# A change to a kernel

A Trainium2 kernel in raw Bass. Each change is traced through the code before it is run; then its result is given, and at the end why.

## The inputs

From the reference program:

~~~python
kernel_name = 'mk_seq_preln_d1_jaxref_r8_412ad1'
_drawn_inputs = setup_inputs
def setup_inputs(seed: int=0):
    np.random.seed(seed)
    _w = jnp.asarray
    def _L0_attn_setup():
        import jax, jax.numpy as jnp
        import numpy as np
        HIDDEN = 256
        N_HEADS = 16
        HEAD_DIM = HIDDEN // N_HEADS
        def rotate_half(x):
            x1, x2 = jnp.split(x, 2, axis=-1)
            return jnp.concatenate([-x2, x1], axis=-1)
        key = jax.random.key(seed)
        k0, k1, k2, k3, k4 = jax.random.split(key, 5)
        B, S = (1, 256)
        scale = 1.0 / np.sqrt(HIDDEN)
        return {'hidden_states': jax.random.normal(k0, (B, S, HIDDEN), dtype=jnp.float32), 'Wq': jax.random.normal(k1, (HIDDEN, HIDDEN), dtype=jnp.float32) * scale, 'Wk': jax.random.normal(k2, (HIDDEN, HIDDEN), dtype=jnp.float32) * scale, 'Wv': jax.random.normal(k3, (HIDDEN, HIDDEN), dtype=jnp.float32) * scale, 'Wo': jax.random.normal(k4, (HIDDEN, HIDDEN), dtype=jnp.float32) * scale, 'gate': jnp.zeros((1, N_HEADS, 1, 1), dtype=jnp.float32)}
    _L0_attn_in = _L0_attn_setup()
    def _L0_ffn_setup():
        import jax, jax.numpy as jnp
        import numpy as np
        B, S, H, F, E, K = (2, 128, 256, 688, 8, 2)
        key = jax.random.key(seed)
        k0, k1, k2, k3, k4 = jax.random.split(key, 5)
        x = jax.random.normal(k0, (B, S, H), dtype=jnp.float32)
        router_w = jax.random.normal(k1, (E, H), dtype=jnp.float32) * 0.02
        gate_w = jax.random.normal(k2, (E, F, H), dtype=jnp.float32) * 0.02
        up_w = jax.random.normal(k3, (E, F, H), dtype=jnp.float32) * 0.02
        down_w = jax.random.normal(k4, (E, H, F), dtype=jnp.float32) * 0.02
        return {'x': x, 'router_w': router_w, 'gate_w': gate_w, 'up_w': up_w, 'down_w': down_w}
    _L0_ffn_in = _L0_ffn_setup()
    _d = {'L0_attn_hidden_states': _L0_attn_in['hidden_states'], 'L0_attn_Wq': _L0_attn_in['Wq'], 'L0_attn_Wk': _L0_attn_in['Wk'], 'L0_attn_Wv': _L0_attn_in['Wv'], 'L0_attn_Wo': _L0_attn_in['Wo'], 'L0_attn_gate': _L0_attn_in['gate'], 'L0_ffn_router_w': _L0_ffn_in['router_w'], 'L0_ffn_gate_w': _L0_ffn_in['gate_w'], 'L0_ffn_up_w': _L0_ffn_in['up_w'], 'L0_ffn_down_w': _L0_ffn_in['down_w']}
    _x0 = _d['L0_attn_hidden_states']
    _d['L0_attn_hidden_states'] = jax.random.normal(jax.random.fold_in(jax.random.key(seed), 1), (1, 1024, 256), dtype=_x0.dtype)
    del _x0
    return _d
def setup_inputs(seed=0):
    import zlib
    import numpy as np
    out = dict(_drawn_inputs(seed))
    spreads = {'L0_attn_gate': (0.0, 0.8)}
    factors = {'L0_ffn_router_w': 3.276,
     'L0_ffn_gate_w': 2.879,
     'L0_ffn_up_w': 2.855,
     'L0_ffn_down_w': 2.86}
    for name, (base, spread) in spreads.items():
        noise = np.random.default_rng([zlib.crc32(name.encode()), seed]).standard_normal(out[name].shape)
        drawn = base * np.exp(spread * noise) if base else spread * noise
        out[name] = jnp.asarray(drawn.astype(out[name].dtype))
    for name, factor in factors.items():
        out[name] = (out[name] * factor).astype(out[name].dtype)
    return out
~~~

## The kernel

This version passes the check below. Parts that the changes do not touch are left out, as marked.

~~~python
import math
from contextlib import ExitStack
import concourse.bass as bass
from concourse import mybir
from concourse.alu_op_type import AluOpType as ALU
import numpy as np
ACT = mybir.ActivationFunctionType
F32, BF16, U32, I32 = mybir.dt.float32, mybir.dt.bfloat16, mybir.dt.uint32, mybir.dt.int32
AX = mybir.AxisListType
P = 128
T, H, NH = 1024, 256, 16
HD = H // NH
TT, HB = T // P, H // P
HALF = T // 2
# ... lines 15 to 27 left out
MORE = (T - CAP + P - 1) // P
NMORE = 16
NSLOT = (E * T) + P
ROW = H + 3
EPS = 1e-5
NQ = NH // 4
UNITS = 2 * NQ
STEPS = 32
GROUPS = 6
QPART = [0, 0, 1, 1, 0, 2]
KPART = [0, 1, 0, 1, 2, 0]
# ... lines 39 to 44 stand in the diff
C_PAD = C_COUNT + NMORE
C_TOK = C_PAD + 1
C_LIST = C_TOK + TT
NCONST = C_LIST + E
def constants():
# ... lines 50 to 52 left out
    c[:, C_MASK:C_MASK + P] = (p // (4 * HD) * 4 + p % 4)[:, None] == p[None] // HD
# ... lines 54 to 59 left out
    c[:, C_PAD] = T + p
    c[:, C_TOK:C_TOK + TT] = np.arange(TT) * P + p[:, None]
# ... lines 62 to 66 left out
def block_kernel(nc, x_d, w_d, rope_d, const_d, gate_d, router_d, gu_d, dn_d, out_d):
    ctx = ExitStack()
    with ctx:
        WORDS = 53200
        mem = ctx.enter_context(nc.sbuf_tensor("mem", [P, WORDS], F32))
        psum = ctx.enter_context(nc.psum_tensor("psum", [P, 8, 512], F32))
        def words(at, *shape, dt=F32, parts=P):
            n = int(np.prod(shape))
            v = mem[0:parts, at:at + (n if dt != BF16 else n // 2)]
            if dt != F32:
                v = v.bitcast(dt)
            names = "abcd"[:len(shape)]
            if len(shape) > 1:
                v = v.rearrange(f"p ({' '.join(names)}) -> p {' '.join(names)}",
                                **dict(zip(names, shape)))
            return v
        G = 0
        gu = words(G, E, HB, 2 * F)
        xn = words(G, TT, H)
        kfeat_tok = words(G, TT, H)
# ... lines 87 to 93 stand in the diff
        parts = words(G + 11776, 2, 3, HB, T, dt=BF16)
        tmp = words(G + 17920, 4, HALF)
        exp_k = words(G + 17920, HB, T)
        resid_3 = words(G + 4096, HB, HALF)
        kfeat = words(G + 19968, HB, T)
        lin_raw = words(G + 17920, HB * TT, P + 8)
        lin_r = words(G + 20608, HB * TT, 8)
        lin_g = words(G + 20736, HB * TT, 8)
        late = G + (E - 1) * HB * 2 * F
        osb = words(late, 2, HALF)
        combT = words(late + 1024, HB, HALF)
        xn2T = words(late + 1024, HB, HALF)
        A = E * HB * 2 * F
        dn = words(A, len(FB), E, H)
        kst = words(A, NQ, 4, T, dt=BF16)
        qst = words(A + 8192, 4, 4, HALF, dt=BF16)
        w_turned = words(A + 11264, 2, HB, H)
        max_ones = mem[SROWS:SROWS + 2, A:A + 2 * NQ * T]
# ... lines 112 to 115 left out
        tmp_odd = words(A + 14336, 4, HALF)
        exp_q = words(A + 14336, HB, T)
        at = [A + 16384]
        def keep(*shape, dt=F32, parts=P):
            n = int(np.prod(shape))
            n = n if dt != BF16 else (n + 1) // 2
            v = words(at[0], *shape, dt=dt, parts=parts)
            at[0] += n
            return v
        x = keep(TT, H)
        b_v = at[0]
        v = keep(TT, HB, P + 8)
        vst = keep(2, TT, 4, 32)
        lin = keep(TT, H)
        b_end = at[0]
        comb = keep(4, H)
        wo = keep(HB, H)
        const = keep(NCONST)
        xn2 = keep(4, K, ROW)
        state = keep(HB, P + 8)
# ... lines 136 to 141 stand in the diff
        omg = keep(NH)
        half_c = keep(TT)
        den_r = keep(4, 4)
        den_g = keep(4, 4)
# ... lines 146 to 154 left out
        chosen = keep(TT, E, dt=BF16)
        tri_b = keep(P, dt=BF16)
        ones_b = keep(P, dt=BF16)
# ... lines 158 to 188 left out
        at[0] = b_v
# ... lines 190 to 195 left out
        ident = const[:, C_ID:C_ID + P]
        xg_d = nc.dram_tensor("xg_d", [NSLOT, ROW], F32).ap()
        sum_d = nc.dram_tensor("sum_d", [T + P, H], F32).ap()
        def sem(name):
            return ctx.enter_context(nc.semaphore(name))
        x_in = [sem(f"x_in{i}") for i in range(4)]
        w_in = [sem(f"w_in{i}") for i in range(3)]
        rope_in, ident_in, const_in, gate_in, wo_in, router_in = (sem(n) for n in
# ... lines 204 to 220 stand in the diff
        k0_in, k_in, q_in = sem("k0_in"), sem("k_in"), sem("q_in")
        sc_ps, max_ready, mhl_ready, mT_ready, mrow_in = (sem(n) for n in
            ("sc_ps", "max_ready", "mhl_ready", "mT_ready", "mrow_in"))
        sct_ps, exp_ready, av_ps, osb_ready, v_staged = (sem(n) for n in
            ("sct_ps", "exp_ready", "av_ps", "osb_ready", "v_staged"))
        oT_ps, oT_read = sem("oT_ps"), sem("oT_read")
        combT_ps, combT_ready, wo_ps, x2_ready, xn2_ready, xn2T_ps, xn2T_ready = (sem(n) for n in
            ("combT_ps", "combT_ready", "wo_ps", "x2_ready", "xn2_ready", "xn2T_ps", "xn2T_ready"))
        lg_ps, lg_read, top_ready, pexp_ready, chosen_ready, rank_ps = (sem(n) for n in
            ("lg_ps", "lg_read", "top_ready", "pexp_ready", "chosen_ready", "rank_ps"))
        slot_ready, more_ready = sem("slot_ready"), sem("more_ready")
        more_in, more_x_ps, more_x, more_gu, more_silu, more_hid, more_h_ps, more_h, more_y, more_yt, more_taken, more_added, more_done = (
            sem(n) for n in ("more_in", "more_x_ps", "more_x", "more_gu", "more_silu", "more_hid", "more_h_ps", "more_h",
                             "more_y", "more_yt", "more_taken", "more_added", "more_done"))
        more_again = sem("more_again")
        sum_init, scattered = sem("sum_init"), [sem("scattered0"), sem("scattered1")]
        gu_in, dn_in = sem("gu_in"), sem("dn_in")
        xg_in = [sem("xg_in0"), sem("xg_in1")]
        xgT_ps, xgT_ready, gu_ps, silu_ready, hid_ready = (sem(n) for n in
            ("xgT_ps", "xgT_ready", "gu_ps", "silu_ready", "hid_ready"))
# ... lines 241 to 247 stand in the diff
        cols = lambda hf: slice(hf * HALF, (hf + 1) * HALF)
        ALL = STEPS * UNITS
        def attention(eng, steps):
            for t in range(PEEL):
                steps(0, t)
            with eng.Fori(0, NQ // 2) as i:
                for t in range(PEEL, 2 * STEPS + PEEL):
                    steps(i, t)
            for t in range(PEEL, NQ * STEPS):
                steps(NQ // 2, t)
# ... lines 258 to 264 stand in the diff
        LAST = STEPS * (UNITS - 1)
        FIRST_X = ALL - 14
        TURN, RETURN = 9, 15
        def has_seven(n):
            u, r = n // STEPS, n % STEPS
            return n >= PEEL and n < NQ * STEPS + TURN - 2 and (r >= RETURN or r < TURN - 2)
# ... lines 271 to 274 left out
        def score_bank(n, t):
            if isinstance(n, int):
                return n % 4 if n >= TAIL else RING[n]
            assert all(RING[k + t] == RING[t + 2 * STEPS] for k in range(0, NQ // 2 * 2 * STEPS, 2 * STEPS)), t
# ... lines 279 to 313 left out
            return 2 * i + t // STEPS, t % STEPS, 2 * STEPS * i + t
        block = ctx.enter_context(nc.Block())
        @block.sync
# ... lines 317 to 326 stand in the diff
                p = qd % 2 * 4 * HD
                return parts[p:p + 4 * HD, w, part, qd // 2, c]
            def k_group(g, qd, c, done):
                sp.dma_start(kst[g * HD:(g + 1) * HD, qd, :, c], quad_rows(0, KPART[g], qd, c)).then_inc(done, 16)
# ... lines 331 to 343 stand in the diff
            def q_stack(qd, hf, sl):
                for g in range(GROUPS):
                    q_group(g, qd, hf, sl)
            def max_rows(u, sl):
                sp.wait_ge(mT_ready, u + 1)
                dst = qst[SROWS:SROWS + 2, sl].rearrange("p j (k b q) -> p (j k) b q", b=4, q=32)
                for b in range(4):
                    sp.dma_start(dst[:, :, b], mT[32 * b:32 * b + 32]).then_inc(mrow_in, 16)
            def stacks(qd):
                k_stack(qd)
                sp.wait_ge(k_in, 16 * GROUPS * qd)
                sp.wait_ge(q_in, 16 * GROUPS * qd)
                q_stack(qd, 0, qd)
# ... lines 357 to 365 stand in the diff
            for u in range(1, NQ + 1):
                sp.wait_ge(exp_ready, STEPS * u)
                sp.wait_ge(q_in, 16 * GROUPS * (u + 3))
                q_stack(u - 1, 1, (u + 3) % 4)
                max_rows(u + 1, (u + 1) % 4)
            for u in (UNITS - 2, UNITS - 1):
                max_rows(u, u % 4)
# ... lines 373 to 376 left out
            def load_xg(t):
                kind, e = TILES[t]
                if kind == "M":
                    for j in range(PER):
                        row = (PER * e + j) * T + 2 * P
# ... lines 382 to 386 left out
            sp.dma_start(sum_d[T:], x[:, 0]).then_inc(sum_init, 16)
# ... lines 388 to 398 left out
            def copy_out():
                sp.dma_start(out_v.rearrange("(p n) h -> p (n h)", p=P),
                             sum_d[0:T].rearrange("(p n) h -> p (n h)", p=P)).then_inc(out_done, 16)
# ... lines 402 to 408 left out
            with sp.If(some):
                sp.wait_ge(more_again, 16 * ENDS)
                with sp.Fori(0, NMORE) as i:
                    with sp.If_lt(sp.to_reg(i), more):
                        row = sp.value_load(row_i[0:1, bass.ts(i, 1)], min_val=0, max_val=E * T)
# ... lines 414 to 416 left out
                copy_out()
                sp.wait_ge(out_done, 32)
        @block.gpsimd
# ... lines 420 to 435 stand in the diff
                nc.gpsimd.tensor_copy(vst[:, sl, :, :, 0:HD], src).then_inc(v_staged, 1)
# ... lines 437 to 450 stand in the diff
                pool.wait_ge(hi_ready[1], i + 1)
                nc.gpsimd.tensor_tensor(RESID_1[i], (kT, qT)[w][:, 1, cols(hf)], parts[:, w, 0, 1, cols(hf)],
                                        ALU.subtract).then_inc(res_ready[1], 1)
            for i in range(3):
                w, hf = QK_IDX[i]
                pool.wait_ge(mid_ready[1], i + 1)
                nc.gpsimd.tensor_tensor(parts[:, w, 2, 1, cols(hf)], RESID_1[i], parts[:, w, 1, 1, cols(hf)],
                                        ALU.subtract).then_inc(lo_ready[1], 1)
# ... lines 459 to 473 stand in the diff
                                    ALU.subtract).then_inc(lo_ready[2], 1)
            for i, (lo, hi) in enumerate(((0, 8), (8, 16))):
                pool.wait_ge(lin_inv, 1)
                src, g = lin_raw[:, lo:hi], slice(lo, hi)
                nc.gpsimd.tensor_tensor(lin_g[:, g].rearrange("p (n b) h -> p n (b h)", b=HB),
                                        lin_r[:, g].rearrange("p (n b) h -> p n (b h)", b=HB),
                                        gate.unsqueeze(1).to_broadcast([P, (hi - lo) // HB, NH]),
                                        ALU.mult).then_inc(pool_step, 1)
                pool.wait_ge(pool_step, i + 1)
                nc.gpsimd.tensor_tensor(lin.rearrange("p n (b h c) -> p (n b) h c", b=HB, c=HD)[:, g],
                                        src[:, :, 0:P].rearrange("p g (h c) -> p g h c", c=HD),
                                        lin_g[:, g].unsqueeze(3).to_broadcast([P, hi - lo, 8, HD]),
                                        ALU.mult).then_inc(lin_scaled, 1)
            pool.wait_ge(lin_ps, len(LIN))
            def load_gate_up(e):
                pool.wait_ge(mrow_in, 64 * (e + 2))
                if e == NQ:
                    pool.wait_ge(q_in, 16 * GROUPS * UNITS)
# ... lines 492 to 525 left out
            def add_rows(t, k, to, done):
                pool.indirect_dma_start(
                    out=to, out_offset=bass.IndirectOffsetOnAxis(ap=token_y[:, t, k:k + 1], axis=0),
                    in_=yt[:, t % NY if t < NT else NY], in_offset=None, compute_op=ALU.add).then_inc(done, 16)
# ... lines 530 to 554 left out
            with pool.If(some):
# ... lines 556 to 560 left out
                with pool.Fori(0, NMORE) as i:
                    with pool.If_lt(pool.to_reg(i), more):
                        pool.wait_ge(more_yt, i + 1)
                        pool.sem_inc(more_taken, 1)
# ... lines 565 to 585 stand in the diff
            def mid_part(i, b, src):
                w, hf = QK_IDX[i]
                return nc.scalar.copy(parts[:, w, 1, b, cols(hf)], src)
            def v_copy(j):
# ... lines 590 to 626 stand in the diff
            for j in range(len(LIN)):
                act.wait_ge(lin_ps, j + 1)
                g0, m = LIN[j][0], len(LIN[j])
                nc.scalar.copy(lin_raw[:, g0:g0 + m],
                               psum[:, LIN_BANK[j], 0:m * LW].rearrange("p (g c) -> p g c", g=m)).then_inc(lin_ready, 1)
            def turned_copy(hf, n):
                if n < 2:
                    act.wait_ge(combT_ps, 2 * hf + n + 1)
                    nc.scalar.copy(combT[:, n], psum[:, bank(hf, n)]).then_inc(combT_ready, 1)
                else:
                    act.wait_ge(xn2T_ps, 2 * hf + n - 1)
                    nc.scalar.copy(xn2T[:, n - 2], psum[:, bank(hf, n + 2)]).then_inc(xn2T_ready, 1)
            def osb_copy(u, par):
                act.wait_ge(av_ps, 8 * u + 8)
                act.wait_ge(lin_scaled, 2)
                nc.scalar.copy(osb[:, par], psum[:, 6]).then_inc(osb_ready, 1)
            def steps(i, t):
# ... lines 644 to 647 left out
                nc.scalar.activation(prob[:, t % 8], psum[:, score_bank(n, t)], ACT.Exp,
                                     scale=HD ** -0.5).then_inc(exp_ready, 1)
# ... lines 650 to 655 left out
            act.wait_ge(lo_ready[1], 3)
# ... lines 657 to 693 left out
        def _(dve):
            V = nc.vector
            chain = [0]
            def link(ins):
# ... lines 698 to 739 stand in the diff
            def rotated(i, b):
                w, hf = QK_IDX[i]
                m = (tmp, tmp_odd)[i % 2]
                return V.tensor_tensor((kT, qT)[w][:, b, cols(hf)], m[:, 2 * b], m[:, 2 * b + 1],
                                       ALU.add if b else ALU.subtract)
            def first_turn(i):
                dve.wait_ge(qk_ps, i + 1)
                link(turns(i, 0))
            def rest(i):
                w, hf = QK_IDX[i]
                dve.wait_ge(hi_ready[0], i + 1)
                V.tensor_tensor(resid[:, i % 2, 0], (kT, qT)[w][:, 0, cols(hf)], parts[:, w, 0, 0, cols(hf)],
                                ALU.subtract).then_inc(res_ready[0], 1)
            def low_part(i):
                w, hf = QK_IDX[i]
                dve.wait_ge(mid_ready[0], i + 1)
                V.tensor_tensor(parts[:, w, 2, 0, cols(hf)], resid[:, i % 2, 0], parts[:, w, 1, 0, cols(hf)],
                                ALU.subtract).then_inc(lo_ready[0], 1)
            def other(i):
                dve.wait_ge(rope_mul, i + 1)
                rotated(i, 1).then_inc(rope_k1, 1)
            first_turn(0)
# ... lines 762 to 767 stand in the diff
            turns(1, 1).then_inc(rope_mul, 1)
            rest(1)
# ... lines 770 to 780 stand in the diff
            def score_side(i, t):
                u, s, _ = place(i, t)
                par, k, pair = t // STEPS % 2, s // 2, STEPS * i + t // 2
# ... lines 784 to 786 left out
                if s == STEPS - 1:
# ... lines 788 to 790 left out
                    V.tensor_tensor(mhl[:, 1], mx[:, par], mhl[:, 0], ALU.subtract).then_inc(mhl_ready, 1)
# ... lines 792 to 794 left out
            def mask_state():
                dve.wait_ge(st_ps, 4)
                src = psum[:, 4, 0:HB * LW].rearrange("p (b c) -> p b c", b=HB)
                mask = const[:, C_MASK:C_MASK + P]
                V.tensor_tensor(state[:, :, 0:P], src[:, :, 0:P], mask.unsqueeze(1).to_broadcast([P, HB, P]), ALU.mult)
                V.tensor_tensor(state[:, :, P:], src[:, :, P:], mask[:, 0:P:HD].unsqueeze(1).to_broadcast([P, HB, 8]),
# ... lines 801 to 807 stand in the diff
                dve.wait_ge(oT_ps, u + 1)
                V.reciprocal(den_r, o[:, :, :, HD]).then_inc(oT_read, 1)
                dve.wait_ge(oT_read, 4 * u + 1)
                om = omg.rearrange("p (q j) -> p q j", q=NQ)[:, qd]
                V.tensor_tensor(den_g, den_r, om.unsqueeze(1).to_broadcast([P, 4, 4]), ALU.mult).then_inc(oT_read, 1)
                dve.wait_ge(oT_read, 4 * u + 2)
                dst = comb.rearrange("p n (q c) -> p q n c", q=NQ)[:, qd]
                V.tensor_tensor(dst.rearrange("p n (j c) -> p n j c", c=HD), o[:, :, :, 0:HD],
                                den_g.unsqueeze(3).to_broadcast([P, 4, 4, HD]), ALU.mult).then_inc(oT_read, 1)
                dve.wait_ge(oT_read, 4 * u + 3)
                dve.wait_ge(lin_scaled, 2)
                src = lin[:, 4 * hf:4 * hf + 4].rearrange("p n (q c) -> p q n c", q=NQ)[:, qd]
                V.tensor_tensor(dst, dst, src, ALU.add).then_inc(oT_read, 1)
            def add_x(hf, n):
                dve.wait_ge(wo_ps, 2 * hf + n + 1)
                c = slice(4 * hf + 2 * n, 4 * hf + 2 * n + 2)
                V.tensor_tensor(x[:, c], x[:, c], psum[:, bank(hf, 2 + n)].rearrange("p (n c) -> p n c", n=2),
                                ALU.add).then_inc(x2_ready, 1)
# ... lines 826 to 830 left out
            def second_norm(hf, k, n):
                if k == n == 0:
                    dve.wait_ge(rstd_ready, 5 + hf)
# ... lines 834 to 838 left out
                V.tensor_scalar(xn2[:, n, k, 0:H], x[:, m], mv[:, m, 0:1], rstd[:, m:m + 1],
                                ALU.subtract, ALU.mult).then_inc(xn2_ready, 1)
            def best(hf):
# ... lines 842 to 847 left out
                V.tensor_tensor(pw_d, top[:, :, 1], top[:, :, 0], ALU.subtract).then_inc(top_ready, 1)
# ... lines 849 to 852 left out
            def choose(hf):
                link(V.tensor_copy(topf, topi[:, :, 0:K]))
                iota = const[:, C_IOTA:C_IOTA + E].unsqueeze(1).to_broadcast([P, 4, E])
                for k in range(K):
                    ins = V.tensor_tensor(onehot[:, k], topf[:, :, k:k + 1].to_broadcast([P, 4, E]), iota, ALU.is_equal)
                link(ins)
                V.tensor_tensor(chosen[:, 4 * hf:4 * hf + 4], onehot[:, 0], onehot[:, 1], ALU.add).then_inc(chosen_ready, 1)
# ... lines 860 to 867 left out
            def positions(hf):
                dve.wait_ge(rank_ps, hf + 1)
                V.tensor_copy(cnt, psum[:, bank(hf, 7), 4 * E:5 * E])
                first = base_1 if hf else const[:, C_LIST:C_LIST + E]
                link(V.tensor_tensor(pos, psum[:, bank(hf, 7), 0:4 * E].rearrange("p (n e) -> p n e", e=E),
                                     first.unsqueeze(1).to_broadcast([P, 4, E]), ALU.add))
                for k in range(K):
                    ins = V.tensor_tensor(sel[:, k], onehot[:, k], pos, ALU.mult)
# ... lines 876 to 882 left out
            def steps(i, t):
# ... lines 884 to 886 left out
                if isinstance(n, int) and n == 6:
                    dve.wait_ge(lin_ready, len(LIN))
                    V.reciprocal(lin_r, lin_raw[:, :, P:]).then_inc(lin_inv, 1)
# ... lines 890 to 935 left out
            def take_meta(t):
# ... lines 937 to 939 left out
                if shared(t):
                    pad = const[:, C_PAD:C_PAD + 1]
                    link(V.tensor_tensor(off[:, K:], m[:, 1:2], pad, ALU.subtract))
                    for k in range(K):
                        ins = V.scalar_tensor_tensor(out=off[:, k:k + 1], in0=m[:, 2:3], scalar=float(k), in1=off[:, K:],
# ... lines 945 to 1000 left out
            V.tensor_scalar(row_i, ex_n, float(E * T), None, ALU.min).then_inc(more_ready, 1)
# ... lines 1002 to 1019 left out
                        dve.wait_ge(more_h_ps, i + 1)
                        turned_hidden(0).then_inc(more_h, 1)
        @block.tensor
# ... lines 1023 to 1074 stand in the diff
                for k, g in enumerate(LIN[j]):
                    n, b = g // HB, g % HB
                    ins = mm(psum[:, LIN_BANK[j], k * LW:(k + 1) * LW], qfeat[:, b, n * P:(n + 1) * P],
                             state[:, b], start=True, stop=True)
                ins.then_inc(lin_ps, 1)
            def score(i, t):
# ... lines 1081 to 1084 left out
                if s == 0:
                    pe.wait_ge(q_in, 16 * GROUPS * (u + 1))
                if kh == 0 and t >= 4:
                    pe.wait_ge(max_ready, pair - 1)
                ins = mm(psum[:, 2 * (k % 2) + kh], qst[0:SROWS, u % 4, j, qb * P:(qb + 1) * P],
                         kst[0:SROWS, u % NQ, j, cols(kh)], start=True, stop=True)
                if kh:
                    ins.then_inc(sc_ps, 1)
            def score_t(i, t):
# ... lines 1094 to 1108 left out
                mm(psum[:, score_bank(n, t)], kst[0:SROWS + 2, u % NQ, j, kb * P:(kb + 1) * P],
                   qst[0:SROWS + 2, u % 4, j], start=True, stop=True).then_inc(sct_ps, 1)
# ... lines 1111 to 1141 left out
            def post(hf, f, k):
                if f == "combT":
                    if hf:
                        pe.wait_ge(oT_read, 4 * (NQ + 2 * k + 2))
                        pe.wait_ge(exp_ready, TAIL)
                    else:
                        pe.wait_ge(oT_read, 4 * NQ)
# ... lines 1149 to 1163 left out
                if f == "xn2T":
                    b = k - 2
                    pe.wait_ge(xn2_ready, 8 * hf + 4)
                    if not hf:
                        pe.wait_ge(xn2T_ready, 1) if b else pe.wait_ge(oT_read, 4 * (NQ + 1))
# ... lines 1169 to 1172 left out
                if f == "logits":
                    pe.wait_ge(xn2T_ready, 2 * hf + 2)
                    pe.wait_ge(router_in, 16)
                    for n in range(4):
                        for b in range(HB):
                            ins = mm(psum[:, bank(hf, 6), n * E:(n + 1) * E], xn2T[:, b, n * P:(n + 1) * P],
                                     router[:, b], start=(b == 0), stop=(b == HB - 1))
                    ins.then_inc(lg_ps, 1)
                if f == "rank":
# ... lines 1182 to 1184 left out
                    mm(o, tri_b, c, start=True, stop=False)
                    for n in range(3):
                        ins = mm(o[:, (n + 1) * E:].rearrange("p (n e) -> p n e", e=E), ones_b,
                                 chosen[:, 4 * hf + n:4 * hf + n + 1].to_broadcast([P, 3 - n, E]), start=False,
                                 stop=(n == 2))
                    o = psum[:, bank(hf, 7), 4 * E:5 * E]
                    for n in range(4):
                        ins = mm(o, ones_b, chosen[:, 4 * hf + n], start=(n == 0), stop=(n == 3))
                    ins.then_inc(rank_ps, 1)
            pe.wait_ge(kst_set, 1)
# ... lines 1195 to 1211 stand in the diff
                if not (isinstance(n, int) and n + LEAD >= ALL):
                    score(i, t + LEAD)
                if t == 4:
                    pe.wait_ge(lin_ready, 5)
# ... lines 1216 to 1224 left out
            def columns(par, es, chunks):
                for c in chunks:
                    for b in range(HB):
                        for j, e in enumerate(es):
# ... lines 1229 to 1327 left out
def kernel(**inputs):
# ... lines 1329 to 1334 left out
    const, rope = constants()
# ... lines 1336 to 1352 left out
~~~

## The check

Each version is built for the chip and then run in the instruction-level simulator with its race detector on. The run must end, and the outputs must be finite and agree with the reference within bounds. A version can fail by a data race, a semaphore race, a deadlock, NaN or inf, wrong values, a read of memory that it has not written, or a refusal by the build. The simulator fills memory that was never written with NaN and refuses most reads of bytes that still belong to an earlier tile.

## Change 1, to the kernel above

~~~diff
--- before.py
+++ after.py
@@ -39,6 +39,7 @@
 SROWS = GROUPS * HD
 LEAD = 44
 PEEL = 11
+WAKE = 18
 MINUS_ONES = float(np.array(0xBF80BF80, np.uint32).view(np.float32))
 C_ID, C_MASK, C_TRI, C_LTI, C_J, C_IOTA = 0, 128, 256, 384, 448, 456
 C_COUNT = C_IOTA + E
@@ -87,7 +88,6 @@
         xnT = words(G + 2048, HB, T)
         qfeat = words(G + 2048, HB, T)
         rope = words(G + 4096, 2, T)
-        relu = words(G + 4096, HB, T)
         wqkv = words(G + 6144, 3, HB, H)
         kT = words(G + 7680, HB, T)
         qT = words(G + 9728, HB, T)
@@ -136,6 +136,8 @@
         stat = keep(TT, 6)
         mv = keep(TT, 2)
         rstd = keep(TT)
+        shift = keep(TT)
+        less = keep(TT)
         gate = keep(NH)
         gate_e = keep(NH)
         gate_1 = keep(NH)
@@ -204,17 +206,17 @@
             ("rope_in", "ident_in", "const_in", "gate_in", "wo_in", "router_in"))
         ones_set, kst_set, xg_set, xg_filled = (sem(n) for n in ("ones_set", "kst_set", "xg_set", "xg_filled"))
         dve_step = sem("dve_step")
-        w_turned_ready = sem("w_turned_ready")
-        var_ready, rstd_ready, xn_ready, xnT_ps, xnT_ready = (sem(n) for n in
-            ("var_ready", "rstd_ready", "xn_ready", "xnT_ps", "xnT_ready"))
+        w_turned_ready = [sem("k_turned"), sem("q_turned")]
+        awake, shift_ready = sem("awake"), sem("shift_ready")
+        var_ready, rstd_ready, xnT_ps, xnT_ready = (sem(n) for n in ("var_ready", "rstd_ready", "xnT_ps", "xnT_ready"))
+        xn_ready = [sem("xn_ready0"), sem("xn_ready1")]
         qk_ps, rope_mul, rope_0, rope_k1, rope_q1 = (sem(n) for n in
             ("qk_ps", "rope_mul", "rope_0", "rope_k1", "rope_q1"))
         hi_ready, res_ready, mid_ready, lo_ready = ([sem(f"{n}{b}") for b in range(3)] for n in
             ("hi_ready", "res_ready", "mid_ready", "lo_ready"))
         lin_inv, lin_scaled, pool_step = sem("lin_inv"), sem("lin_scaled"), sem("pool_step")
         v_ps, v_ready = sem("v_ps"), sem("v_ready")
-        neg_ready, relu_ready, nexp_ready, feat_ready = (sem(n) for n in
-            ("neg_ready", "relu_ready", "nexp_ready", "feat_ready"))
+        neg_ready, nexp_ready, feat_ready = (sem(n) for n in ("neg_ready", "nexp_ready", "feat_ready"))
         kft_ps, kft_ready, st_ps, st_ready, lin_ps, lin_ready = (sem(n) for n in
             ("kft_ps", "kft_ready", "st_ps", "st_ready", "lin_ps", "lin_ready"))
         gexp_ready = sem("gexp_ready")
@@ -241,7 +243,10 @@
         hidT_ps, hidT_ready, y_ps, y_ready, y_added = (sem(n) for n in
             ("hidT_ps", "hidT_ready", "y_ps", "y_ready", "y_added"))
         out_done = sem("out_done")
-        QK_IDX = [(0, 0), (0, 1), (1, 0), (1, 1)]
+        QK_IDX = [(0, 0), (1, 0), (0, 1), (1, 1)]
+        QK_BANK = [4, 6, 0, 2]
+        ONES_V = NQ * T * 3 // 4
+        LIN_TURN = [(0, 0), (1, 0), (0, 1), (1, 1)]
         out_v = out_d.rearrange("o n h -> (o n) h")
         x_v = x_d.rearrange("o (n p) h -> p (o n) h", p=P)
         banks = lambda i, n: psum[:, i:i + n, :].rearrange("p b c -> p (b c)")
@@ -258,7 +263,7 @@
         LW = P + 8
         LIN = [list(range(g, min(g + 3, HB * TT))) for g in range(0, HB * TT, 3)]
         LIN_BANK = [4, 5, 6, 7, 6, 7]
-        LIN_STEP = [35, 37, 38, 40, 41, 43]
+        LIN_STEP = [31, 33, 35, 37, 39, 41]
         def bank(hf, idx):
             return (4, 6, 5, 4, 6, 7, 6, 6)[idx] if hf else 7
         TAIL = ALL - LEAD + 4
@@ -317,10 +322,12 @@
         def _(sp):
             for i in range(4):
                 sp.dma_start(x[:, 2 * i:2 * i + 2, :], x_v[:, 2 * i:2 * i + 2, :]).then_inc(x_in[i], 16)
-                if i == 0:
-                    sp.dma_start(ident, const_d[:, 0:P]).then_inc(ident_in, 16)
+            sp.dma_start(ident, const_d[:, 0:P]).then_inc(ident_in, 16)
+            sp.dma_start(wqkv[:, 1], w_d[:, 1]).then_inc(w_in[1], 16)
+            sp.dma_start(rope, rope_d).then_inc(rope_in, 16)
             sp.dma_start(const[:, P:], const_d[:, P:]).then_inc(const_in, 16)
-            sp.dma_start(wqkv[:, 1], w_d[:, 1]).then_inc(w_in[1], 16)
+            sp.dma_start(wqkv[:, 2], w_d[:, 2]).then_inc(w_in[2], 16)
+            sp.dma_start(gate, gate_d.to_broadcast([P, NH])).then_inc(gate_in, 16)
             sp.dma_start(wo, w_d[:, 3]).then_inc(wo_in, 16)
             sp.dma_start(router, router_d).then_inc(router_in, 16)
             def quad_rows(w, part, qd, c):
@@ -331,13 +338,14 @@
             def q_group(g, qd, hf, sl):
                 sp.dma_start(qst[g * HD:(g + 1) * HD, sl], quad_rows(1, QPART[g], qd, cols(hf))).then_inc(q_in, 16)
             def first_stacks(i):
-                for part, ready in enumerate((hi_ready, mid_ready, lo_ready)):
+                w, hf = QK_IDX[i]
+                for part, ready in ((0, hi_ready), (2, lo_ready)):
                     sp.wait_ge(ready[0], i + 1)
                     for g in range(GROUPS):
-                        if i < 2 and KPART[g] == part:
-                            k_group(g, 0, cols(i), k0_in)
-                        if i == 2 and QPART[g] == part:
-                            q_group(g, 0, 0, 0)
+                        if w == 0 and KPART[g] == part:
+                            k_group(g, 0, cols(hf), k0_in)
+                        if w == 1 and QPART[g] == part:
+                            q_group(g, 0, hf, 0)
             def k_stack(qd):
                 for g in range(GROUPS):
                     k_group(g, qd, slice(0, T), k_in)
@@ -357,9 +365,9 @@
             for i in range(3):
                 first_stacks(i)
             stacks(1)
+            max_rows(0, 0)
             sp.wait_ge(lo_ready[1], 3)
             stacks(2)
-            max_rows(0, 0)
             stacks(3)
             sp.wait_ge(lo_ready[2], 1)
             max_rows(1, 1)
@@ -420,16 +428,21 @@
         def _(pool):
             pool.memset(e_base, math.e)
             pool.memset(half_c, -0.5).then_inc(ones_set, 1)
-            pool.memset(v[:, :, :, P:].rearrange("p n b c -> p (n b) c"), 1.0).then_inc(ones_set, 1)
-            pool.memset(vst.rearrange("p a n j c -> p (a n j c)"), 1.0).then_inc(ones_set, 1)
-            pool.wait_ge(ones_set, 3)
-            pool.memset(max_ones[:, NQ * T:], MINUS_ONES).then_inc(ones_set, 1)
-            pool.wait_ge(ones_set, 4)
+            pool.wait_ge(ones_set, 1)
+            pool.memset(max_ones[:, ONES_V:], MINUS_ONES).then_inc(ones_set, 1)
+            pool.wait_ge(ones_set, 2)
             def reciprocal_root(c, n):
                 pool.wait_ge(var_ready, n)
                 nc.gpsimd.tensor_tensor(rstd[:, c], rstd[:, c], half_c[:, c], ALU.pow).then_inc(rstd_ready, 1)
             for g in range(4):
-                reciprocal_root(slice(2 * g, 2 * g + 2), g + 1)
+                c = slice(2 * g, 2 * g + 2)
+                reciprocal_root(c, g + 1)
+                if g < 3:
+                    pool.wait_ge(rstd_ready, g + 1)
+                    nc.gpsimd.tensor_tensor(shift[:, c], less[:, c], rstd[:, c], ALU.mult).then_inc(shift_ready, 1)
+            pool.memset(v[:, :, :, P:].rearrange("p n b c -> p (n b) c"), 1.0).then_inc(ones_set, 1)
+            pool.memset(vst.rearrange("p a n j c -> p (a n j c)"), 1.0).then_inc(ones_set, 1)
+            pool.wait_ge(ones_set, 4)
             def stage_v(u, sl, qd):
                 c = qd % 2 * 4 * HD
                 src = v[:, :, qd // 2, c:c + 4 * HD].rearrange("p n (j c) -> p n j c", c=HD)
@@ -437,14 +450,27 @@
             def fill(lo, hi):
                 pool.dma_start(xg_d[lo:hi].rearrange("(n p) h -> p n h", p=P),
                                xn2[:, 0, 0:1].to_broadcast([P, (hi - lo) // P, ROW])).then_inc(xg_filled, 16)
-            pool.wait_ge(xg_set, 1)
-            for e in range(3):
-                fill(e * T, (e + 1) * T)
-            for i in (2, 3):
+            def other(i):
                 w, hf = QK_IDX[i]
                 m = (tmp, tmp_odd)[i % 2]
                 pool.wait_ge(rope_mul, i + 1)
                 nc.gpsimd.tensor_tensor(qT[:, 1, cols(hf)], m[:, 2], m[:, 3], ALU.add).then_inc(rope_q1, 1)
+            def feature(to, src, e, hf, n):
+                c = cols(hf)
+                pool.wait_ge(nexp_ready, n)
+                nc.gpsimd.tensor_tensor(to[:, :, c], to[:, :, c], e[:, :, c], ALU.add).then_inc(feat_ready, 1)
+            pool.wait_ge(res_ready[0], 2)
+            other(1)
+            other(3)
+            for hf in range(2):
+                feature(kfeat, kT, exp_k, hf, hf + 1)
+            pool.wait_ge(xg_set, 1)
+            pool.wait_ge(k0_in, 2 * 16 * GROUPS)
+            pool.wait_ge(q_in, 16 * GROUPS)
+            for e in range(3):
+                fill(e * T, (e + 1) * T)
+            for hf in range(2):
+                feature(qfeat, qT, exp_q, hf, hf + 3)
             pool.wait_ge(lo_ready[0], 2)
             for i in range(3):
                 w, hf = QK_IDX[i]
@@ -459,15 +485,8 @@
             pool.wait_ge(v_ready, 4)
             stage_v(0, 0, 0)
             stage_v(1, 1, 1)
-            pool.wait_ge(relu_ready, 1)
-            pool.wait_ge(nexp_ready, 1)
-            nc.gpsimd.tensor_tensor(kfeat, relu, exp_k, ALU.add).then_inc(feat_ready, 1)
-            pool.wait_ge(relu_ready, 2)
-            pool.wait_ge(nexp_ready, 2)
-            nc.gpsimd.tensor_tensor(qfeat, qfeat, exp_q, ALU.add).then_inc(feat_ready, 1)
             c = cols(1)
             pool.wait_ge(hi_ready[2], 1)
-            pool.wait_ge(feat_ready, 1)
             nc.gpsimd.tensor_tensor(resid_3, qT[:, :, c], parts[:, 1, 0, :, c], ALU.subtract).then_inc(res_ready[2], 1)
             pool.wait_ge(mid_ready[2], 1)
             nc.gpsimd.tensor_tensor(parts[:, 1, 2, :, c], resid_3, parts[:, 1, 1, :, c],
@@ -565,21 +584,29 @@
                         add_rows(NT, 0, sum_d, more_added)
         @block.scalar
         def _(act):
+            act.wait_ge(ones_set, 1)
+            nc.scalar.activation(gate_1[:, 0:TT], half_c, ACT.Exp)
+            act.wait_ge(x_in[0], 16)
             act.dma_start(wqkv[:, 0], w_d[:, 0]).then_inc(w_in[0], 16)
-            act.dma_start(gate, gate_d.to_broadcast([P, NH])).then_inc(gate_in, 16)
-            act.wait_ge(x_in[3], 16)
-            act.dma_start(rope, rope_d).then_inc(rope_in, 16)
-            act.dma_start(wqkv[:, 2], w_d[:, 2]).then_inc(w_in[2], 16)
-            act.wait_ge(gate_in, 16)
-            nc.scalar.activation(gate_e, gate, ACT.Exp, scale=-1.0).then_inc(gexp_ready, 1)
-            for w in range(2):
-                act.wait_ge(w_in[w], 16)
-                nc.scalar.copy(w_turned[:, w].rearrange("p b (q r j) -> p (b q) j r", r=HD, j=4),
-                               wqkv[:, w].rearrange("p b (q j r) -> p (b q) j r", j=4, r=HD)).then_inc(w_turned_ready, 1)
-            for hf in range(2):
+            def normalise(g):
+                act.wait_ge(shift_ready, g + 1)
+                for n in (2 * g, 2 * g + 1):
+                    nc.scalar.activation(xn[:, n], x[:, n], ACT.Identity, bias=shift[:, n:n + 1],
+                                         scale=rstd[:, n:n + 1]).then_inc(xn_ready[g // 2], 1)
+            def turned_xn(hf):
                 for b in range(HB):
                     act.wait_ge(xnT_ps, 2 * hf + b + 1)
                     nc.scalar.copy(xnT[:, b, cols(hf)], psum[:, 2 * hf + b]).then_inc(xnT_ready, 1)
+            normalise(0)
+            normalise(1)
+            turned_xn(0)
+            normalise(2)
+            act.wait_ge(w_in[1], 16)
+            nc.scalar.copy(w_turned[:, 1].rearrange("p b (q r j) -> p (b q) j r", r=HD, j=4),
+                           wqkv[:, 1].rearrange("p b (q j r) -> p (b q) j r", j=4, r=HD)).then_inc(w_turned_ready[1], 1)
+            turned_xn(1)
+            act.wait_ge(gate_in, 16)
+            nc.scalar.activation(gate_e, gate, ACT.Exp, scale=-1.0).then_inc(gexp_ready, 1)
             def hi_part(i, b):
                 w, hf = QK_IDX[i]
                 return nc.scalar.copy(parts[:, w, 0, b, cols(hf)], (kT, qT)[w][:, b, cols(hf)])
@@ -590,37 +617,51 @@
                 act.wait_ge(v_ps, j + 1)
                 nc.scalar.copy(v[:, 2 * j:2 * j + 2, :, 0:P],
                                psum[:, 4 + j].rearrange("p (n b c) -> p n b c", n=2, b=HB)).then_inc(v_ready, 1)
+            def second_part_rows(i):
+                w, hf = QK_IDX[i]
+                act.wait_ge(mid_ready[0], i + 1)
+                for g in range(GROUPS):
+                    to = slice(g * HD, (g + 1) * HD)
+                    if w == 0 and KPART[g] == 1:
+                        act.dma_start(kst[to, 0, :, cols(hf)], parts[0:4 * HD, w, 1, 0, cols(hf)]).then_inc(k0_in, 16)
+                    if w == 1 and QPART[g] == 1:
+                        act.dma_start(qst[to, 0], parts[0:4 * HD, w, 1, 0, cols(hf)]).then_inc(q_in, 16)
+            def feature_parts(to, e, src, hf):
+                c = cols(hf)
+                nc.scalar.activation(e[:, :, c], src[:, :, c], ACT.Relu, scale=-1.0).then_inc(neg_ready, 1)
+                nc.scalar.activation(to[:, :, c], src[:, :, c], ACT.Relu)
+                neg[0] += 1
+                act.wait_ge(neg_ready, neg[0])
+                nc.scalar.activation(e[:, :, c], e[:, :, c], ACT.Exp, scale=-1.0).then_inc(nexp_ready, 1)
+            def turned_features(i):
+                b, g = LIN_TURN[i]
+                act.wait_ge(kft_ps, i + 1)
+                nc.scalar.copy(kfeat_tok[:, 4 * g:4 * g + 4, b * P:(b + 1) * P],
+                               psum[:, 4 + 2 * b + g].rearrange("p (n c) -> p n c", n=4)).then_inc(kft_ready, 1)
+            neg = [0]
             for i in range(3):
                 act.wait_ge(rope_0, i + 1)
                 hi_part(i, 0).then_inc(hi_ready[0], 1)
                 act.wait_ge(res_ready[0], i + 1)
                 mid_part(i, 0, resid[:, i % 2, 0]).then_inc(mid_ready[0], 1)
+                second_part_rows(i)
+            act.wait_ge(rope_k1, 2)
+            for hf in range(2):
+                feature_parts(kfeat, exp_k, kT, hf)
+            for j in range(4):
+                v_copy(j)
             for i in range(3):
-                act.wait_ge(rope_q1, 1) if i == 2 else act.wait_ge(rope_k1, i + 1)
+                act.wait_ge(rope_q1, 1) if i == 1 else act.wait_ge(rope_k1, i // 2 + 1)
                 hi_part(i, 1).then_inc(hi_ready[1], 1)
-                if i:
-                    v_copy(i - 1)
-            act.wait_ge(rope_mul, 4)
-            nc.scalar.activation(relu, kT, ACT.Relu).then_inc(relu_ready, 1)
+            act.wait_ge(rope_0, 4)
+            act.wait_ge(rope_q1, 2)
+            for hf in range(2):
+                feature_parts(qfeat, exp_q, qT, hf)
+                for i in (2 * hf, 2 * hf + 1):
+                    turned_features(i)
             for i in range(3):
                 act.wait_ge(res_ready[1], i + 1)
                 mid_part(i, 1, RESID_1[i]).then_inc(mid_ready[1], 1)
-            nc.scalar.activation(exp_k, kT, ACT.Relu, scale=-1.0).then_inc(neg_ready, 1)
-            act.wait_ge(neg_ready, 1)
-            nc.scalar.activation(exp_k, exp_k, ACT.Exp, scale=-1.0).then_inc(nexp_ready, 1)
-            v_copy(2)
-            v_copy(3)
-            act.wait_ge(rope_0, 4)
-            act.wait_ge(rope_q1, 2)
-            nc.scalar.activation(qfeat, qT, ACT.Relu).then_inc(relu_ready, 1)
-            nc.scalar.activation(exp_q, qT, ACT.Relu, scale=-1.0).then_inc(neg_ready, 1)
-            act.wait_ge(neg_ready, 2)
-            nc.scalar.activation(exp_q, exp_q, ACT.Exp, scale=-1.0).then_inc(nexp_ready, 1)
-            for i in range(4):
-                b, g = i // 2, i % 2
-                act.wait_ge(kft_ps, i + 1)
-                nc.scalar.copy(kfeat_tok[:, 4 * g:4 * g + 4, b * P:(b + 1) * P],
-                               psum[:, 4 + i].rearrange("p (n c) -> p n c", n=4)).then_inc(kft_ready, 1)
             hi_part(3, slice(0, HB)).then_inc(hi_ready[2], 1)
             act.wait_ge(res_ready[2], 1)
             mid_part(3, slice(0, HB), resid_3).then_inc(mid_ready[2], 1)
@@ -698,42 +739,45 @@
                 chain[0] += 1
                 ins.then_inc(dve_step, 1)
                 dve.wait_ge(dve_step, chain[0])
-            def spreads(lo, hi):
+            def spreads(lo, hi, first=False):
                 for n in range(lo, hi):
                     ins = V.bn_aggr(mv[:, n], stat[:, n])
                 link(ins)
+                if first:
+                    V.tensor_scalar(less[:, lo:hi], mv[:, lo:hi, 0], -1.0, None, ALU.mult)
                 V.tensor_scalar(rstd[:, lo:hi], mv[:, lo:hi, 1], EPS, None, ALU.add).then_inc(var_ready, 1)
-            def normalise(i):
-                dve.wait_ge(rstd_ready, i + 1)
-                for n in (2 * i, 2 * i + 1):
-                    V.tensor_scalar(xn[:, n], x[:, n], mv[:, n, 0:1], rstd[:, n:n + 1],
-                                    ALU.subtract, ALU.mult).then_inc(xn_ready, 1)
-            V.memset(max_ones[:, 0:NQ * T], MINUS_ONES).then_inc(kst_set, 1)
+            V.memset(ones_b, 1.0).then_inc(awake, 1)
+            V.memset(max_ones[:, 0:ONES_V], MINUS_ONES).then_inc(kst_set, 1)
             for i in range(4):
                 dve.wait_ge(x_in[i], 16)
                 for n in (2 * i, 2 * i + 1):
                     ins = V.bn_stats(stat[:, n], x[:, n])
                 link(ins)
-                spreads(2 * i, 2 * i + 2)
-                if i:
-                    normalise(i - 1)
-            normalise(3)
-            dve.wait_ge(ident_in, 16)
+                spreads(2 * i, 2 * i + 2, first=True)
+            dve.wait_ge(w_in[0], 16)
+            V.tensor_copy(w_turned[:, 0].rearrange("p b (q r j) -> p (b q) j r", r=HD, j=4),
+                          wqkv[:, 0].rearrange("p b (q j r) -> p (b q) j r", j=4, r=HD)).then_inc(w_turned_ready[0], 1)
+            dve.wait_ge(rstd_ready, 4)
+            for n in (6, 7):
+                V.tensor_scalar(xn[:, n], x[:, n], mv[:, n, 0:1], rstd[:, n:n + 1],
+                                ALU.subtract, ALU.mult).then_inc(xn_ready[1], 1)
             dve.wait_ge(const_in, 16)
             V.tensor_copy(tri_b, const[:, C_TRI:C_TRI + P])
-            V.memset(ones_b, 1.0)
             V.memset(xn2[:, 0, 0, 0:H + 1], 0.0)
             V.memset(xn2[:, 0, 0, H + 2:ROW], float(K))
             V.tensor_copy(xn2[:, 0, 0, H + 1:H + 2], const[:, C_PAD:C_PAD + 1]).then_inc(xg_set, 1)
-            dve.wait_ge(gexp_ready, 1)
-            link(V.tensor_scalar(gate_1, gate_e, 1.0, None, ALU.add))
-            link(V.reciprocal(gate, gate_1))
-            link(V.tensor_tensor(omg, gate, gate_e, ALU.mult))
+            def gates():
+                dve.wait_ge(gexp_ready, 1)
+                link(V.tensor_scalar(gate_1, gate_e, 1.0, None, ALU.add))
+                link(V.reciprocal(gate, gate_1))
+                link(V.tensor_tensor(omg, gate, gate_e, ALU.mult))
             dve.wait_ge(rope_in, 16)
             def turns(i, b):
-                m, p = (tmp, tmp_odd)[i % 2], 4 + 2 * (i % 2)
-                if i >= 2:
-                    dve.wait_ge((rope_0, rope_k1)[b], i - 1)
+                m, p = (tmp, tmp_odd)[i % 2], QK_BANK[i]
+                if i >= 2 and b:
+                    dve.wait_ge((rope_k1, rope_q1)[i % 2], 1)
+                elif i >= 2:
+                    dve.wait_ge(rope_0, i - 1)
                 c = cols(QK_IDX[i][1])
                 V.tensor_tensor(m[:, 2 * b], psum[:, p + b], rope[:, 0, c], ALU.mult)
                 return V.tensor_tensor(m[:, 2 * b + 1], psum[:, p + 1 - b], rope[:, 1, c], ALU.mult)
@@ -762,6 +806,7 @@
             rotated(0, 0).then_inc(rope_0, 1)
             turns(0, 1).then_inc(rope_mul, 1)
             rest(0)
+            other(0)
             first_turn(1)
             low_part(0)
             rotated(1, 0).then_inc(rope_0, 1)
@@ -770,11 +815,11 @@
             first_turn(2)
             low_part(1)
             rotated(2, 0).then_inc(rope_0, 1)
-            other(0)
+            turns(2, 1).then_inc(rope_mul, 1)
             rest(2)
-            turns(2, 1).then_inc(rope_mul, 1)
+            gates()
             low_part(2)
-            other(1)
+            other(2)
             first_turn(3)
             rotated(3, 0).then_inc(rope_0, 1)
             turns(3, 1).then_inc(rope_mul, 1)
@@ -801,7 +846,7 @@
                                 ALU.mult).then_inc(st_ready, 1)
             for s in range(LEAD):
                 score_side(0, s)
-                if s == 32:
+                if s == 27:
                     mask_state()
             def mix(u, qd, hf):
                 o = psum[:, 7].rearrange("p (b j c) -> p b j c", b=4, j=4)
@@ -1023,52 +1068,61 @@
         def _(pe):
             def mm(*a, **k):
                 return nc.tensor.matmul(*a, **k)
-            pe.wait_ge(ident_in, 16)
-            for hf in range(2):
-                pe.wait_ge(xn_ready, 4 * hf + 4)
+            pe.wait_ge(awake, 1)
+            for n in range(WAKE):
+                mm(psum[:, 7].rearrange("p (a c) -> p a c", a=4), ones_b, ones_b.unsqueeze(1).to_broadcast([P, 4, P]),
+                   start=True, stop=True)
+            def turn_xn(hf):
+                pe.wait_ge(xn_ready[hf], 4)
                 for b in range(HB):
                     for n in range(4):
                         ins = nc.tensor.transpose(psum[:, 2 * hf + b, n * P:(n + 1) * P],
                                                   xn[:, 4 * hf + n, b * P:(b + 1) * P], ident)
                     ins.then_inc(xnT_ps, 1)
-            for i, (w, hf) in enumerate(QK_IDX):
-                pe.wait_ge(xnT_ready, 2 * hf + 2)
-                pe.wait_ge(w_turned_ready, w + 1)
-                if i >= 2:
-                    pe.wait_ge(rope_mul, i - 1)
+            def keys_queries(i):
+                w, hf = QK_IDX[i]
+                pe.wait_ge(w_turned_ready[w], 1)
                 for o in range(HB):
                     for b in range(HB):
-                        ins = mm(psum[:, 4 + 2 * (i % 2) + o], w_turned[:, w, b, o * P:(o + 1) * P],
+                        if o == 0:
+                            pe.wait_ge(xnT_ready, 2 * hf + b + 1)
+                        ins = mm(psum[:, QK_BANK[i] + o], w_turned[:, w, b, o * P:(o + 1) * P],
                                  xnT[:, b, cols(hf)], start=(b == 0), stop=(b == HB - 1))
                 ins.then_inc(qk_ps, 1)
+            pe.wait_ge(ident_in, 16)
+            turn_xn(0)
+            keys_queries(0)
+            turn_xn(1)
+            for i in range(1, 4):
+                keys_queries(i)
             pe.wait_ge(w_in[2], 16)
             def values(n):
                 if n % 4 == 0:
-                    pe.wait_ge(rope_mul, 3 + n // 4)
+                    pe.wait_ge(rope_mul, 1 + n // 4)
                 for b in range(HB):
                     ins = mm(psum[:, 4 + n // 2, (n % 2) * H:(n % 2 + 1) * H], xnT[:, b, n * P:(n + 1) * P],
                              wqkv[:, 2, b], start=(b == 0), stop=(b == HB - 1))
                 if n % 2:
                     ins.then_inc(v_ps, 1)
-            for n in range(4):
+            for n in range(TT):
                 values(n)
             def lin_turn(b, g):
-                pe.wait_ge(feat_ready, 1)
+                pe.wait_ge(feat_ready, g + 1)
                 pe.wait_ge(v_ready, 4)
                 for n in range(4):
                     ins = nc.tensor.transpose(psum[:, 4 + 2 * b + g, n * P:(n + 1) * P],
                                               kfeat[:, b, (4 * g + n) * P:(4 * g + n + 1) * P], ident)
                 ins.then_inc(kft_ps, 1)
             def lin_state(b, g):
-                pe.wait_ge(kft_ready, 2 * b + g + 1)
-                pe.wait_ge(ones_set, 2)
+                pe.wait_ge(kft_ready, LIN_TURN.index((b, g)) + 1)
+                pe.wait_ge(ones_set, 3)
                 for n in range(4 * g, 4 * g + 4):
                     ins = mm(psum[:, 4, b * LW:(b + 1) * LW], kfeat_tok[:, n, b * P:(b + 1) * P], v[:, n, b],
                              start=(n == 0), stop=(n == TT - 1))
                 ins.then_inc(st_ps, 1)
             def lin_out(j):
                 if j == 0:
-                    pe.wait_ge(feat_ready, 2)
+                    pe.wait_ge(feat_ready, 4)
                     pe.wait_ge(st_ready, 1)
                 if j > 3:
                     pe.wait_ge(lin_ready, j - 1)
@@ -1195,17 +1249,16 @@
             pe.wait_ge(ones_set, 4)
             pe.wait_ge(k0_in, 2 * 16 * GROUPS)
             for s in range(LEAD):
+                if s in (0, 2):
+                    pe.wait_ge(rope_mul, 3 + s // 2)
                 score(0, s)
-                if s in (3, 5, 7, 9):
-                    values(4 + (s - 3) // 2)
-                if s in (23, 24, 25, 26):
-                    lin_turn((s - 23) // 2, (s - 23) % 2)
-                if s in (31, 32, 33, 34):
-                    lin_state((s - 31) // 2, (s - 31) % 2)
+                if s in (12, 13, 16, 17):
+                    lin_turn(*LIN_TURN[(12, 13, 16, 17).index(s)])
+                if s in (20, 21, 22, 23):
+                    lin_state((s - 20) // 2, (s - 20) % 2)
                 if s in LIN_STEP:
                     lin_out(LIN_STEP.index(s))
             pe.wait_ge(lin_ready, 2)
-            pe.wait_ge(ones_set, 3)
             def steps(i, t):
                 u, r, n = place(i, t)
                 score_t(i, t)
~~~

### Trace

1. The hunks, in order.
- `WAKE = 18`; `relu` removed; `shift`, `less` added to `keep`.
- `w_turned_ready` and `xn_ready` become pairs; `awake`, `shift_ready` added; `relu_ready` removed.
- `QK_IDX` = (0,0),(1,0),(0,1),(1,1); `QK_BANK` = 4,6,0,2; `ONES_V`, `LIN_TURN`, new `LIN_STEP`.
- Sync: loads reordered; `first_stacks` issues parts 0 and 2 only; `max_rows(0, 0)` earlier.
- Pool: memsets reordered, `shift` product, `other(1)`, `other(3)`, per-half `feature`, fills later; wait `feat_ready, 1` before `resid_3` removed.
- Scalar: warm-up Exp into `gate_1`, `normalise`, `second_part_rows` DMAs on `k0_in` and `q_in`, `feature_parts`, `turned_features`.
- Vector: `less`, `w_turned[:, 0]` copy, `xn` 6 and 7, `gates()`, new waits in `turns`, `mask_state` at s=27.
- Tensor: warm-up matmuls in bank 7, `keys_queries`, `values` moved, `lin_turn` and `lin_state` retimed.

2. The first norm. Pool reads `less` after `var_ready`, which fires on the later vector instruction. `shift_ready` reaches 3 and Scalar waits 1, 2, 3. `xn_ready[0]` gets 4 from Scalar. `xn_ready[1]` gets 2 from `normalise(2)` and 2 from Vector, and the tensor engine waits for the full 4, so either order gives the same bytes. x·rstd − mean·rstd equals the old formula.

3. Stack counts on `k0_in` and `q_in`. `KPART = [0, 1, 0, 1, 2, 0]`: Sync issues four groups per half and Scalar two, so twelve DMAs give 192 = `2 * 16 * GROUPS`. `QPART = [0, 0, 1, 1, 0, 2]`: four plus two give 96. Could the wait `q_in, 96` be met by later DMAs? `stacks(1)` holds `sp.wait_ge(q_in, 16 * GROUPS * qd)` before its own `q_stack`, so it cannot. `stacks(1)` reads part 1 after `lo_ready[0]` 3, which follows `mid_ready[0]` 3.

4. PSUM banks for keys and queries. Trips i=0 and 1 use banks 4-5 and 6-7. Trip i=2 writes banks 0-1, whose `xnT` copies were awaited in trip 0. Trip i=3 writes banks 2-3 after `xnT_ready` 3 and 4 were awaited in trip 2. `values(0)` writes bank 4 after `rope_mul` 1 and `values(4)` writes bank 6 after `rope_mul` 2, each the last read of those banks. `score` s=0 waits `rope_mul` 3 and s=2 waits 4, matching banks 0-1 and 2-3 if k = s // 2; that line is left out for `score`.

5. Does the new order deadlock? Pool waits `res_ready[0], 2` (Vector `rest(1)`), then runs `other(1)`, giving `rope_q1` 1. `turns(3, 1)` waits on that and gives `rope_mul` 4, which frees `other(3)`. `rest(1)` needs only `hi_ready[0]` 2 from Scalar. Scalar's later wait `res_ready[1]` needs Pool past `feature(qfeat…)`, which needs `nexp_ready` 3 and 4, and these are issued before it. `kft_ps` needs `feat_ready` 1 and 2, `v_ready` 4 and `max_ready`, none behind that wait. No cycle forms.

6. Aliases at G+17920. `tmp` spans words 17920–19967, the same as `exp_k`. Scalar writes `exp_k` after `rope_k1, 2`. That increment is Vector's `other(2)`, the last reader of `tmp`, placed after `rotated(2, 0)`. `exp_q` overlays `tmp_odd` and is written after `rope_0, 4` and `rope_q1, 2`, which cover its last readers. Both overlays are ordered.

7. Aliases at G+2048 and G+4096. `qfeat` overlays `xnT`; Scalar has passed `v_ps` 4 in `v_copy(3)` first. `resid_3` overlays `rope` and is written after `hi_ready[2]`, behind `rope_q1, 2`, behind `rope_mul` 4. With `relu` gone, the removed wait `feat_ready, 1` guarded nothing that is still there. The placement of `resid` and `RESID_1` is left out.

8. `lin_state` in bank 4 at s=20..23. Trip (0,0) waits `kft_ready` 1, the copy out of bank 4 itself (4 + 2·0 + 0). Trip (0,1) waits 3, trip (1,0) waits 2 and trip (1,1) waits 4. Group b=0 ends before b=1 starts, so the start flag clears only bits of a finished group. `ones_set, 3` covers the `v` ones memset, now third. The removed tensor wait `ones_set, 3` is covered by `ones_set, 4`.

9. The warm-up activation. Scalar issues `nc.scalar.activation(gate_1[:, 0:TT], half_c, ACT.Exp)` with no `then_inc`. Its read of `half_c` is closed by `act.wait_ge(ones_set, 1)`. Its write is overwritten by Vector's `tensor_scalar(gate_1, gate_e, …)` after `gexp_ready, 1`. That increment sits on a later scalar activation. The Trainium skill, PSUM — Partial Sum Buffer, states that the scalar queue is strict FIFO and that an engine-attached increment fires on completion. The kernel's `turns` likewise signals two writes with one increment. The overwrite is ordered through that later increment.

10. Same-engine neighbours on Vector. The Trainium skill, VectorE: DVE Perf Modes, warns that a same-engine read after write needs a semaphore. `less` reads `mv` after `link`. `first_turn(2)` overwrites `m[:, 0]` after `rope_0, 1`. `turns(2, 1)` overwrites `tmp[:, 2]` after `rope_k1, 1`, which is `other(0)`. `turns(3, 1)` waits `rope_q1, 1`. `other(0)` waits `rope_mul` 1. Each pair has its wait.

11. Same-engine neighbours on Scalar and Pool. In `feature_parts` the Exp waits `neg_ready`. The Relu into `to` carries no increment and precedes the Exp that raises `nexp_ready`, which Pool awaits. `turned_features` writes `kfeat_tok` over `xn`, long read. Pool's `shift` product reads `rstd` after `rstd_ready, g + 1`. `stage_v` follows `ones_set, 4`.

12. `max_ones` split. Vector writes words 0 to `ONES_V` = 3072 and Pool writes 3072 to 8191, disjoint columns on partitions 96-97. The tensor engine waits `kst_set` 1 and `ones_set` 4. The stack DMAs write partitions 0-95 only. `max_rows(0, 0)` writes `qst` at A+8192, outside that range, after `mT_ready` 1, which does not depend on later Sync work.

13. Bank 7. The warm-up matmuls read `ones_b` after `awake`, write 512 columns from a broadcast moving operand of the kind `rank` uses, and precede trip i=1 on the same in-order engine. The dropped `dve.wait_ge(ident_in, 16)` matters only if Vector reads `ident`; `C_TRI` = 256 and `C_MASK` = 128 lie in the `const_in` load. `lin_out(0)` at s=31 waits `st_ready`, after `st_ps` 4. It then writes banks 4 to 7, all emptied by `kft_ready` 4.

14. `w_turned` at A+11264 spans to A+12287, inside `qst` (A+8192 to A+12287), slot 3. `q_stack` for slot 3 comes after `lo_ready[1], 3`, which follows Pool's `other(3)` and so `qk_ps` 4. The weights are no longer read by then.

15. Weighing. No count mismatch, cycle or unordered overlay appears in the printed lines. The riskiest new access is the write of `exp_k` over `tmp`, closed by `act.wait_ge(rope_k1, 2)`. The next is the unsignalled warm-up write to `gate_1`, closed by `dve.wait_ge(gexp_ready, 1)`. Residual risk lies in the left-out placement of `resid` and `RESID_1`, where a data race would be the likeliest failure. The forecast is a pass.

Verdict before the run: it passes the check (chance of passing: 62 in 100).

### Result

The version passed the check.

## Why change 1 passed

A near version failed with a data race:

~~~text
RaceCondition: Serialization hazard (Pool instruction with Q7 core 6 writing SBUF partitions 96-111 then Pool instruction with Q7 core 0 writing SBUF partitions 96-111): the earlier instruction is Pool instruction #6 and engine Pool is only synchronized with Pool instructions through #4 when the current instruction issues; two Q7 cores both reading, or both writing, the same 16 SBUF partitions at the same time can corrupt data and hang the Pool engine (seen on trn2 hardware). Make the Pool engine wait for the earlier instruction's completion before it issues the current one.
Earlier instruction:
[cut]
~~~

From that version to this one:

~~~diff
--- before.py
+++ after.py
@@ -429,4 +429,5 @@
             pool.memset(e_base, math.e)
             pool.memset(half_c, -0.5).then_inc(ones_set, 1)
+            pool.wait_ge(ones_set, 1)
             pool.memset(max_ones[:, ONES_V:], MINUS_ONES).then_inc(ones_set, 1)
             pool.wait_ge(ones_set, 2)
~~~

The tightest place is the new start of the Pool block. `pool.memset(max_ones[:, ONES_V:], MINUS_ONES)` writes a view `mem[SROWS:SROWS + 2, ...]` with `SROWS` = 6·16 = 96. In a Pool compute instruction the Q7 cores are counted from the operand's start partition, so core 0 writes inside partitions 96-111. `pool.memset(half_c, -0.5)` starts at partition 0 and spans 128, so core 6 writes 96-111 (16·6 = 96). The bytes are disjoint, but the cores differ on the same 16 partitions.

The deciding rule comes from the message: two Q7 cores both writing the same 16 partitions at once is a hazard, and the Pool engine must wait for the earlier instruction's completion. The Trainium skill, GPSIMD Engine Reference, says consecutive Pool instructions are no barrier between cores.

`pool.wait_ge(ones_set, 1)` closes the front side; `pool.wait_ge(ones_set, 2)` closes the back side. The near version lacks the first wait and failed with core 6 then core 0 on 96-111: earlier instruction #6, synchronized only through #4. The text naming the pair is cut. The core 0 write is the `max_ones` memset, which stands right after the one line that differs, and the earlier write is one of the two memsets before it; the `half_c` memset, its direct neighbour, fits #6. Before the change, `pool.wait_ge(ones_set, 3)` guarded the same memset. The pass is a simulator result; a chip run is not run.

The trace in hindsight. No single step decided it: the count and overlay checks in steps 3, 4, 6 and 8 hold on recount, but the trace missed the tightest place. Step 12 treated the `max_ones` split only as "disjoint columns" between Vector and Pool and never set the Pool memset against its Pool neighbour `half_c`, so `pool.wait_ge(ones_set, 1)` went unexamined. Step 15 therefore ranked `exp_k` over `tmp` riskiest. One sentence of step 13 is false as written: `lin_out(0)` writes only bank 4 (`LIN_BANK[0]`), banks 5 to 7 belong to the later `lin_out` calls, and bank 4 is refilled by `lin_state`, so `st_ready` frees it, not `kft_ready` 4. The wait is present, so the conclusion stands. Step 4 rested on the left-out `k` of `score`, step 7 on the left-out `resid` and `RESID_1`, step 13 on unseen Vector uses of `ident`. The pass settles these, and the `gate_1` doubt of step 9, for the simulator only.

To carry over. When a change reorders Pool instructions, compare the start partitions of neighbours: one starting at partition 96 beside one that starts at 0 and spans 128, both reading or both writing, puts two Q7 cores on partitions 96-111. Look for a completion wait on each side, even where the bytes are disjoint.
